# A change to a kernel

A Trainium2 kernel in raw Bass. Each change is traced through the code before it is run; then its result is given, and at the end why.

## The inputs

The reference program's inputs, by name, type and shape:

~~~text
L0_attn_x: float32 [4, 256, 256]
L0_attn_Wq: float32 [128, 256]
L0_attn_Wk: float32 [128, 256]
L0_attn_Wv: float32 [256, 256]
L0_attn_Wog: float32 [256, 256]
L0_attn_Wig: float32 [8, 256]
L0_attn_big: float32 [8]
L0_attn_Wfg: float32 [8, 256]
L0_attn_bfg: float32 [8]
L0_attn_gamma: float32 [8, 32]
L0_attn_Wout: float32 [256, 256]
L0_ffn_router_w: float32 [16, 256]
L0_ffn_expert_bias: float32 [16]
L0_ffn_gate_proj: float32 [16, 256, 224]
L0_ffn_up_proj: float32 [16, 256, 224]
L0_ffn_down_proj: float32 [16, 224, 256]
L1_attn_Wq: float32 [128, 256]
L1_attn_Wk: float32 [128, 256]
L1_attn_Wkg1: float32 [16, 256]
L1_attn_Wkg2: float32 [128, 16]
L1_attn_bkg2: float32 [128]
L1_attn_Wv: float32 [256, 256]
L1_attn_Wg: float32 [256, 256]
L1_attn_bg: float32 [256]
L1_attn_Wo: float32 [256, 256]
L1_ffn_gate_weight: float32 [32, 256]
L1_ffn_gate_up_proj: float32 [32, 192, 256]
L1_ffn_down_proj: float32 [32, 256, 96]
L1_ffn_layer_alpha: float32 []
~~~

## The kernel

This version passes the check below. Parts that the changes do not touch are left out, as marked.

~~~python
import itertools
from contextlib import ExitStack
import concourse.bass as bass
from concourse import mybir
ALU = mybir.AluOpType
ACT = mybir.ActivationFunctionType
F32 = mybir.dt.float32
F32R = mybir.dt.float32r
BF16 = mybir.dt.bfloat16
U32 = mybir.dt.uint32
I32 = mybir.dt.int32
AX_X = mybir.AxisListType.X
P = 128
BANK = 512
def build_kernel(nc, a, out):
    B, S, D = a["x"].shape
    T = B * S
    NT = T // P
    KD = D // P
    TB = S // P
    HALF = NT // 2
    NH0 = 8
    DV0 = D // NH0
    DQ0 = P // NH0
    CAP = 15.0
    EPS_M = 1e-6
    NH1 = 16
    DV1 = D // NH1
    DK1 = P // NH1
    GATE_NORM = 16.0
    KSCALE = 128.0 ** -0.5
    EPS_G = 1e-5
    EPS_LN = 1e-5
    TAU = 0.05
    E0, I0 = a["gateup0"].shape[0], a["gateup0"].shape[2] // 2
    PAIR, QUAD = 2, 4
    E1, I1 = a["gateup1"].shape[0] * QUAD, a["gateup1"].shape[2] // 2 // QUAD
    V0, O0, Q0, K0, IG0, FG0 = 0, D, 2 * D, 2 * D + P, 2 * D + 2 * P, 2 * D + 2 * P + 32
    W0C = FG0 + 32
    V1, G1, Q1, K1, Z1 = 0, D, 2 * D, 2 * D + P, 2 * D + 2 * P
    W1C = Z1 + P
    with ExitStack() as ctx:
        def sb(name, shape, dt=F32):
            return ctx.enter_context(nc.sbuf_tensor(name, shape, dt))
        def sem(name):
            return ctx.enter_context(nc.semaphore(name))
        PS = ctx.enter_context(nc.psum_tensor("PS", [P, 8, BANK], F32))
        def bank(n):
# ... lines 49 to 54 stand in the diff
        ident = sb("ident", [P, P])
        identb = sb("identb", [P, P], BF16)
        futb = sb("futb", [P, P], BF16)
        zb = sb("zb", [P, BANK], BF16)
        head_masks = sb("head_masks", [P, 4])
        gate_b = sb("gate_b", [P, 2])
        gate_bs = sb("gate_bs", [P, 2])
        gamma = sb("gamma", [P, KD])
        bias_r0 = sb("bias_r0", [P, E0])
        alpha = sb("alpha", [P, 1])
        bkg = sb("bkg", [P, 1])
        bg = sb("bg", [1, D])
        wkg2 = sb("wkg2", [16, P])
        iota_e = sb("iota_e", [P, E1])
        first8 = sb("first8", [P, 8])
        sums = sb("sums", [P, E0 + E1 + NH1])
        wr_sum = sums[:, 0:E0 + E1]
        head_sum = sums[:, E0 + E1:E0 + E1 + NH1]
        block2 = sb("block2", [P, 2, 2 * NH1])
        sel0 = sb("sel0", [P, B * NH0], F32R)
        rep1 = sb("rep1", [P, 8, P], F32R)
        earlier = sb("earlier", [P, P], BF16)
# ... lines 77 to 84 stand in the diff
        XL = sb("XL", [P, KD, T], F32R)
        HTH, HTL = XH, XL
        OGATE = sb("OGATE", [P, NT, D])
        HC = sb("HC", [P, NT, D])
        QT = sb("QT", [P, T])
        LT = QT[0:2 * (E0 + E1), :]
        VXC = NT * NH0 * (DV0 + 1)
        FA_WORDS = KD * T + KD * W0C + VXC + DV0 + 2 * T + KD * D + 2 * BANK
        SQ = sb("SQ", [P, 4, D])
        FA = sb("FA", [P, FA_WORDS])
        at = 0
        def take(n):
            nonlocal at
            at += n
            return FA[:, at - n:at]
        XT = take(KD * T).rearrange("p (k t) -> p k t", k=KD)
        W0T = take(KD * W0C).rearrange("p (k n) -> p k n", k=KD)
        VXF = take(VXC + DV0)
        VX = VXF[:, 0:VXC].rearrange("p (t h v) -> p t h v", t=NT, h=NH0)
        KTE = take(T)
        KTO = take(T)
        AOT = take(2 * BANK).rearrange("p (n c) -> p n c", n=2)
        WO0T = take(KD * D).rearrange("p (k n) -> p k n", k=KD)
        at = 0
        DEC = take(T)
        KT = take(T)
        STATE = take(2 * T).rearrange("p (s t) -> p s t", s=2)
        QS = take(2 * T).rearrange("p (s t) -> p s t", s=2)
        OT = take(KD * T).rearrange("p (k t) -> p k t", k=KD)
        GLA_WORDS = at
        packed_at = FA[:, 0:NT * E0 * TOP0].rearrange("p (t e k) -> p t e k", t=NT, e=E0)
        packed_sum = FA[:, 512:512 + NT * TOP0]
        packed_off = FA[:, 576:576 + E0]
        passed = FA[0:1, 1024:1024 + TABLE * E0].rearrange("p (i e) -> p i e", i=TABLE)
# ... lines 119 to 127 stand in the diff
        MD = 2 * D
        SLOT = 2 * MG + 2 * MD
        EW3 = sb("EW3", [P, 2 * SLOT + max(2 * KD * W0C, 2 * KD * T)], F32R)
        RA = EW3[:, 2 * SLOT:]
        W3 = EW3[:, 0:3 * SLOT].rearrange("p (s c) -> p s c", s=3)
        W0H = RA[:, 0:KD * W0C].rearrange("p (k n) -> p k n", k=KD)
        W0L = RA[:, KD * W0C:2 * KD * W0C].rearrange("p (k n) -> p k n", k=KD)
        VTH = RA[:, 0:KD * T].rearrange("p (k t) -> p k t", k=KD)
        VTL = RA[:, KD * T:2 * KD * T].rearrange("p (k t) -> p k t", k=KD)
        DR = D + E0
        WO0H = sb("WO0H", [P, KD, DR], F32R)
        WO0L = sb("WO0L", [P, KD, DR], F32R)
        W1T = XB[:, :, :].rearrange("p t d -> p (t d)")[:, 0:KD * W1C].rearrange("p (k n) -> p k n", k=KD)
        W1H = sb("W1H", [P, KD, W1C], F32R)
        W1L = sb("W1L", [P, KD, W1C], F32R)
        WO1T = HC[:, 0:KD, :]
        WO1H = sb("WO1H", [P, KD, D], F32R)
        WO1L = sb("WO1L", [P, KD, D], F32R)
        WRT = sb("WRT", [P, KD, E0 + E1])
        WRC = E0 + E1
        WRS = sb("WRS", [P, KD, 2 * WRC], F32R)
        GI = sb("GI", [P, S])
        GF = sb("GF", [P, S])
        slots_f = GI[:, 0:NT * TOP0]
        ranked = GF[:, 0:HALF * E0 * TOP0].rearrange("p (t e k) -> p t e k", t=HALF, e=E0)
        etiles, elast, efirst = [GI[:, NT * TOP0 + n * E0:NT * TOP0 + (n + 1) * E0] for n in range(3)]
        NL = sb("NL", [P, S])
        AS = sb("AS", [P, S])
        MX = sb("MX", [P, S])
        rolled = NL[:, 0:P]
        NMH = sb("NMH", [P, S], F32R)
        NML = sb("NML", [P, S])
# ... lines 160 to 178 left out
        EQ = sb("EQ", [P, NT, E1])
# ... lines 180 to 183 left out
        slots, packed = [tix[:].rearrange("p t k -> p (t k)")[:, c:c + NT * TOP0] for c in (0, NT * TOP0)]
# ... lines 185 to 191 left out
        round_mark = sb("round_mark", [P, 3])
# ... lines 193 to 224 left out
        packed_ready = sem("packed_ready")
# ... lines 226 to 273 left out
        gu_done = sem("gu_done")
        sil_done = sem("sil_done")
        h_ready = sem("h_ready")
        ht_done = sem("ht_done")
        hhi_done = sem("hhi_done")
        hlo_done = sem("hlo_done")
        dn_done = sem("dn_done")
        g_mm = sem("g_mm")
        g_read = sem("g_read")
        kg_abs = sem("kg_abs")
        kg_ln = sem("kg_ln")
        kg_log_sigmoid = sem("kg_log_sigmoid")
        dec_ready = sem("dec_ready")
        z_ready = sem("z_ready")
        vt_mm = sem("vt_mm")
        vt_hi = sem("vt_hi")
        vt_lo = sem("vt_lo")
        og_mm = sem("og_mm")
        og_silu = sem("og_silu")
        vr_mm = sem("vr_mm")
        d1_done = sem("d1_done")
        s_done = sem("s_done")
        qs_done = sem("qs_done")
        qs_last = sem("qs_last")
        o_mm = sem("o_mm")
        qs_used = sem("qs_used")
        zero_set = sem("zero_set")
        xg_zero = sem("xg_zero")
        mask_ready = sem("mask_ready")
        rank_mm = sem("rank_mm")
        slots_ready = sem("slots_ready")
        tables_ready = sem("tables_ready")
# ... lines 306 to 312 stand in the diff
        sx_lo = sem("sx_lo")
        sgu_done = sem("sgu_done")
        ssil_done = sem("ssil_done")
        sh_ready = sem("sh_ready")
        sht_done = sem("sht_done")
        shh_done = sem("shh_done")
        shl_done = sem("shl_done")
# ... lines 320 to 325 stand in the diff
            def link(self, ins):
                ins.then_inc(self.s, 1)
                self.n += 1
                self.eng.wait_ge(self.s, self.n)
            def mark(self, ins):
                ins.then_inc(self.s, 1)
                self.n += 1
                return self.n
            def need(self, n):
                self.eng.wait_ge(self.s, n)
        def y_bank(t):
            return bank((2, 3, 4, 5, 6, 7, 0, 1)[t])
        def col(ap, n):
            return ap.unsqueeze(2).broadcast_to([P, ap.shape[1], n])
        def wait_past(eng, s, count):
            if not isinstance(count, int) or count > 0:
                eng.wait_ge(s, count)
        def wait_x(eng, n, t):
            before = (n - 1) * (NT // 2)
            if t // 2 % 2:
                eng.wait_ge(x_act, NT + before + 2 * (t // 4) + t % 2 + 1)
            else:
                eng.wait_ge(x_dve, before + 2 * (t // 4) + t % 2 + 1)
        class Moe:
            def __init__(self, n, E, I, pair, parts, chunks, top):
                self.n, self.E, self.I, self.pair, self.parts = n, E // (pair * parts), I * pair, pair, parts
                self.group = pair * parts
                self.top = top
                self.units = NT
                self.total = self.E * self.units
                self.body = 2 * self.units
                self.IC = chunks
                self.IP = self.I * parts // chunks
# ... lines 359 to 366 left out
            def buffers(self, par):
# ... lines 368 to 374 left out
                else:
                    g = [FA[:, 0:n], RA[:, 0:n], RA[:, n:2 * n]]
                    d = [FA[:, GLA_WORDS:GLA_WORDS + self.dcols], RA[:, 2 * n:2 * n + self.dcols],
# ... lines 378 to 420 left out
        def _(sp):
            sp.dma_start(XT, a["xT"].rearrange("(k p) t -> p k t", p=P)).then_inc(ld_xt, 16)
            sp.dma_start(W0T, a["w0T"].rearrange("(k p) n -> p k n", p=P)).then_inc(ld_w0, 16)
            consts = [(ident[:], a["ident"]), (identb[:], a["identb"]), (futb[:], a["futb"]),
                      (head_masks[:], a["head_masks"]), (gate_b[:], a["gate_b"]), (gamma[:], a["gamma"]),
                      (bias_r0[:], a["bias_r0"]), (alpha[:], a["alpha"]), (bkg[:], a["bkg"]), (bg[:], a["bg"]),
# ... lines 427 to 435 left out
            def load_expert(m, e, par, free_at):
# ... lines 437 to 440 left out
                sp.dma_start(land_g.rearrange("p (k c) -> p k c", k=KD),
                             gate_up[bass.ds(e, 1)].rearrange("o (k p) i -> p (o k) i", p=P)
                             ).then_inc(ld_exp[par], 16)
                sp.dma_start(land_d.rearrange("p (c d) -> p c d", d=D),
                             src[bass.ds(e, 1)].rearrange("o (c p) d -> p (o c) d", p=m.IP)
# ... lines 446 to 459 left out
        def _(pool):
# ... lines 461 to 471 left out
            ch.link(pool.memset(round_mark[:], 0.0))
# ... lines 473 to 483 left out
            def split_expert(m, par, loaded, free_at, ordinal):
# ... lines 485 to 487 left out
                pool.tensor_tensor(round_mark[:, 0:1], round_mark[:, 1:2], round_mark[:, 2:3], ALU.add)
# ... lines 489 to 498 left out
            for e in range(3):
                if e == 2:
                    pool.wait_ge(vo_mm, NT)
                split_expert(m, e, loads * (e // 2 + 1), None, e)
            pool.tensor_tensor(round_mark[:, 0:1], round_mark[:, 1:2], round_mark[:, 2:3], ALU.add).then_inc(gu_split, 3)
            ch.n += 6
            for t in range(NT):
                pool.wait_ge(hc_ready, t + 1)
                pool.tensor_tensor(OGATE[:, t, :], OGATE[:, t, :], HC[:, t, :], ALU.mult).then_inc(og_ready, 1)
            split(BGH, BGL, bg[:]).then_inc(w_split, 1)
            chained = ch.n - 6
            pool.wait_ge(xg_zero, 16)
            for t in range(NT):
                if t % HALF == 0:
                    pool.wait_ge(slots_ready, t // HALF + 1)
                pool.wait_ge(x_act, t + 1)
                for k in range(TOP0):
                    n = t * TOP0 + k
                    pool.indirect_dma_start(
                        out=xg, out_offset=bass.IndirectOffsetOnAxis(ap=slots[:, n:n + 1], axis=0),
                        in_=XB[:, t, :], in_offset=None).then_inc(scattered, 16)
            pool.wait_ge(tables_ready, 1)
            for e in range(3, m.E):
                free_at = pool.value_load(tiles_to[0:1, e - 3:e - 2], min_val=1, max_val=SLOT_TILES)
                g, gh, gl, d, dh, dl = m.slot(e)
                pool.wait_ge(ld_exp[e % 2], loads * (e // 2 + 1))
                pool.wait_ge(sgu_done, free_at)
                pool.tensor_tensor(round_mark[:, 0:1], round_mark[:, 1:2], round_mark[:, 2:3], ALU.add)
                pool.tensor_scalar(gh, g, 1.0, 0.0, ALU.mult, ALU.add).then_inc(pool_chain, 1)
                pool.wait_ge(pool_chain, chained + 2 * e + 1)
                pool.tensor_tensor(gl, g, gh.bitcast(F32), ALU.subtract).then_inc(gu_split, 1)
                pool.wait_ge(tiles_done, free_at)
                pool.tensor_tensor(round_mark[:, 0:1], round_mark[:, 1:2], round_mark[:, 2:3], ALU.add)
# ... lines 532 to 548 stand in the diff
            pool.wait_ge(q_ready, 4)
            g, gh, gl, d, dh, dl = m.buffers(0)
            done = chained + 2 * EB[1]
            for v in range(DV1):
                pool.wait_ge(s_done, v + 1)
                if v >= 2:
                    pool.wait_ge(qs_used, v - 1)
                c = slice(BANK if v == DV1 - 1 else 0, T)
                pool.tensor_tensor(QS[:, v % 2, c], STATE[:, v % 2, c], QT[:, c], ALU.mult).then_inc(qs_done, 1)
                if v == 1:
                    pool.wait_ge(ld_exp[0], had + loads)
                    pool.tensor_scalar(gh, g, 1.0, 0.0, ALU.mult, ALU.add).then_inc(pool_chain, 1)
                if v == 3:
                    pool.tensor_scalar(dh, d, 1.0, 0.0, ALU.mult, ALU.add).then_inc(pool_chain, 1)
                if v in (5, 7):
                    pool.wait_ge(pool_chain, done + 1)
                    c = slice((v - 5) // 2 * m.gcols // 2, (v - 3) // 2 * m.gcols // 2)
                    pool.tensor_tensor(gl[:, c], g[:, c], gh[:, c].bitcast(F32), ALU.subtract)
                if v == 9:
                    pool.wait_ge(pool_chain, done + 2)
                    pool.tensor_tensor(dl, d, dh.bitcast(F32), ALU.subtract).then_inc(exp_split, 1)
            pool.wait_ge(weights_ready, 2)
            split_expert(m, 1, had + loads, None, EB[1] + 1)
            with pool.Fori(1, m.E // 2) as i:
                for par in range(2):
                    split_expert(m, par, i * loads + (had + loads),
                                 i * m.body + (UB[1] + (par + 1) * m.units - m.body), i * 2 + (EB[1] + par))
        @block.scalar
        def _(act):
            ch = Counter(act, act_chain)
            warmed = itertools.count()
            def warm(func):
                c = next(warmed)
                act.activation(act_scratch[:, c:c + 1], ident[:, 0:1], func)
            act.wait_ge(ld_xt, 16)
            for k in range(KD):
                act.activation(XH[:, k, :], XT[:, k, :], ACT.Copy).then_inc(xt_hi, 1)
            act.wait_ge(v_centred, 1)
            act.activation(W0H[:, :, V0:V0 + D], W0T[:, :, V0:V0 + D], ACT.Copy).then_inc(w0v_hi, 1)
            act.wait_ge(gate_bias, 1)
            act.wait_ge(gate_mm, 1)
            act.activation(GI[:], bank(0)[:, 0:S], ACT.Tanh, bias=gate_bs[:, 0:1], scale=1.0 / CAP).then_inc(tanh_done, 1)
            act.wait_ge(zero_set, 1)
# ... lines 592 to 597 stand in the diff
            act.wait_ge(qk_mm, 2)
            for hf in range(2):
                act.activation(QT[:, hf * BANK:(hf + 1) * BANK], bank(2 + hf), ACT.Copy).then_inc(q_ready, 1)
            act.wait_ge(ones_set, 1)
            for t in range(NT):
                act.wait_ge(vo_mm, t + 1)
                act.activation(VX[:, t, :, 0:DV0], bank(6 + t % 2)[:, 0:D].rearrange("p (h v) -> p h v", h=NH0), ACT.Copy)
                act.activation(OGATE[:, t, :], bank(6 + t % 2)[:, D:2 * D], ACT.Sigmoid).then_inc(vo_done, 1)
            act.wait_ge(nl_ready, 1)
            act.activation(NL[:], NL[:], ACT.Exp).then_inc(floor_ready, 1)
            act.wait_ge(at_ready, 1)
            def square(t):
                act.wait_ge(hc_ready, t + 1)
                if t >= 4:
                    act.wait_ge(sq_read, t - 3)
                act.activation(SQ[:, t % 4, :], HC[:, t, :], ACT.Square).then_inc(sq_done, 1)
            def turned_hi(p):
                act.wait_ge(tp_done, p + 1)
                act.activation(HTH[:, :, 2 * p * P:(2 * p + 2) * P], bank(p % 2).rearrange("p (k c) -> p k c", k=KD), ACT.Copy
                               ).then_inc(hi_done, 1)
            def half_x(f):
                for t in range(f * HALF, (f + 1) * HALF):
                    act.wait_ge(lg_ready, t + 1)
                    act.activation(XB[:, t, :], y_bank(t)[:, 0:D], ACT.Identity, bias=nb[:, t:t + 1],
                                   scale=rstd[:, t:t + 1]).then_inc(x_act, 1)
            def half_rstd(f):
                tiles = slice(f * HALF, (f + 1) * HALF)
                act.wait_ge(ln_var, f + 1)
                act.activation(rstd[:, tiles], rv[:, tiles], ACT.Sqrt).then_inc(ln_rstd, 1)
            for u in range((B + 1) * NH0):
                b, h = u // NH0, u % NH0
                if b < B:
                    act.wait_ge(r_ready, u + 1)
# ... lines 631 to 667 left out
                        act.activation(dst[:, t, :], bank(4 + t // 2)[:, (t % 2) * D:(t % 2 + 1) * D], ACT.Identity,
                                       bias=nb[:, t:t + 1], scale=rstd[:, t:t + 1]).then_inc(x_act, 1)
                warm(ACT.Exp)
            def evacuate_logits():
                act.wait_ge(rt_mm, 1)
                act.activation(LT[:, 0:BANK], bank(0)[0:2 * WRC, :], ACT.Copy).then_inc(lt_read, 1)
            def router_exp(n, E):
                act.wait_ge(rt_max, n + 1)
                act.activation(PR[:, :, 0:E], LG[:, :, 0:E], ACT.Exp).then_inc(rt_exp, 1)
                warm(ACT.Silu)
            def moe_act(m):
                IP, I = m.IP, m.I
                def silu(pos, u, j):
                    s, q = (pos * m.parts + j) % 2, m.part(u, j)
                    act.wait_ge(gu_done, q + 1)
                    wait_past(act, h_ready, q - 1)
                    act.activation(SIL[:, s, 0:I], bank(s)[:, 0:I], ACT.Silu).then_inc(sil_done, 1)
                def hi(pos, u):
                    s = pos % 2
                    act.wait_ge(ht_done, u + 1)
                    wait_past(act, dn_done, u - 1)
                    act.activation(EHH[0:IP, s, 0:m.IC * P], bank(2 + s)[0:IP, 0:m.IC * P], ACT.Copy).then_inc(hhi_done, 1)
                run_units(act, m, silu, [(hi, 1)])
            room = xg.rearrange("(n p) d -> n p d", p=P)
            rows = {}
            row_regs = [act.alloc_register(f"row{j}") for j in range(ROWS_AT_ONCE)]
            def load_tile(i):
                if i % ROWS_AT_ONCE == 0:
                    act.load(row_regs, tile_rows[0:1, i:i + ROWS_AT_ONCE])
                    for j, reg in enumerate(row_regs):
                        rows[i + j] = act.snap(reg, min_val=0, max_val=E0 * NT - 1)
                act.dma_start(XG[:, i % 4, :], room[bass.ds(rows[i], 1)].rearrange("o p d -> p (o d)")
# ... lines 700 to 705 stand in the diff
                def tokens_hi(i):
                    act.wait_ge(sx_tp, i + 1)
                    c = slice((i % 8) * P, (i % 8 + 1) * P)
                    act.activation(XH[:, :, c], bank(2 + i % 2)[:, 0:D].rearrange("p (k c) -> p k c", k=KD), ACT.Copy
                                   ).then_inc(sx_hi, 1)
                act.wait_ge(tables_ready, 1)
                act.wait_ge(scattered, 16 * NT * TOP0)
                for i in range(3):
                    load_tile(i)
                tokens_hi(0)
                for i in range(N + 3):
                    if i + 1 < N:
                        tokens_hi(i + 1)
                    if i + 3 < N:
                        if i >= 1:
                            act.wait_ge(sx_tp, i)
                        load_tile(i + 3)
                    if i < N:
                        act.wait_ge(sgu_done, i + 1)
                        if i >= 2:
                            act.wait_ge(sh_ready, i - 1)
                        act.activation(SIL[:, i % 2, 0:I], bank(i % 2)[:, 0:I], ACT.Silu).then_inc(ssil_done, 1)
                    if 0 <= i - 1 < N:
                        v = i - 1
                        act.wait_ge(sht_done, v + 1)
                        if v >= 2:
                            act.wait_ge(tiles_done, v - 1)
                        act.activation(EHH[0:IP, v % 2, 0:IC * P], bank(4 + v % 2)[0:IP, 0:IC * P], ACT.Copy
                                       ).then_inc(shh_done, 1)
                    if 0 <= i - 3 < N:
                        store_tile(i - 3)
                    if 0 <= i - 2 < N:
                        v = i - 2
                        act.wait_ge(tiles_done, v + 1)
                        if v >= 4:
                            act.wait_ge(yg_st[v % 4], 16 * (v // 4))
                        act.activation(YO[:, v % 4, :], bank(6 + v % 2)[:, 0:D], ACT.Copy).then_inc(y_evac, 1)
            def layernorm_pairs(dst, hi):
                warm(ACT.Sqrt)
                for p in range(NT // 2):
# ... lines 746 to 748 left out
                    if p % 2:
                        act.wait_ge(ln_bias, LN_BASE[1] + p + 1)
                        for t in (2 * p, 2 * p + 1):
                            act.activation(dst[:, t, :], XB[:, t, :], ACT.Identity, bias=nb[:, t:t + 1],
# ... lines 753 to 767 left out
            act.activation(t3[:, :, 0:TOP0], t1[:, :, 0:TOP0], ACT.Exp).then_inc(rt_exp, 1)
# ... lines 769 to 809 left out
            layernorm(2, XB)
# ... lines 811 to 816 left out
        def _(dve):
            ch = Counter(dve, dve_chain)
            dve.memset(zb[:], 0.0).then_inc(zb_set, 1)
            dve.memset(EQ[:], 0.0).then_inc(zero_set, 1)
# ... lines 821 to 892 left out
            def early_guess():
                dve.wait_ge(sq_read, HALF)
                ch.link(dve.tensor_scalar(early, early, NH0 / D, EPS_M, ALU.mult, ALU.add))
                ch.link(dve.tensor_scalar(early_scale.bitcast(I32), early.bitcast(I32), -0.5, 1597463007.0, ALU.mult, ALU.add))
# ... lines 897 to 943 left out
            def half_picks(f):
# ... lines 945 to 953 left out
                shape = [P, HALF, E0, TOP0]
                with nc.allow_low_precision(reason="the picks are zero or one"):
                    ch.link(dve.tensor_tensor(picks[:, tiles], iota_e[:, 0:E0].unsqueeze(1).unsqueeze(3).broadcast_to(shape),
                                              tif[:, tiles, 0:TOP0].unsqueeze(2).broadcast_to(shape), ALU.is_equal))
                    dve.tensor_reduce(chosen[:, f * HALF * E0:(f + 1) * HALF * E0].rearrange("p (t e) -> p t e", t=HALF),
                                      picks[:, tiles], AX_X, ALU.add).then_inc(mask_ready, 1)
            def half_slots(f):
                n, shape = HALF * TOP0, [P, HALF, E0, TOP0]
                dve.wait_ge(rank_mm, f + 1)
                ranks = bank(2 + f)[:, 0:HALF * E0].rearrange("p (t e) -> p t e", t=HALF)
                ch.link(dve.tensor_tensor(ranked, picks[:, f * HALF:(f + 1) * HALF], ranks.unsqueeze(3).broadcast_to(shape),
# ... lines 965 to 968 left out
            def dispatch_constants():
                dve.memset(onesb, 1.0)
                dve.tensor_scalar(room_first, iota_e[0:1, 0:E0], float(T), None, ALU.mult)
# ... lines 972 to 974 left out
                ch.link(dve.tensor_scalar(tile_no[:, E1:TABLE], iota_e[0:1, 0:TABLE - E1], float(E1), None, ALU.add))
# ... lines 976 to 1093 left out
            def route1():
# ... lines 1095 to 1098 left out
                f8 = first8[:].unsqueeze(1).broadcast_to([P, NT, 8])
# ... lines 1100 to 1107 left out
            def combine(m, i):
# ... lines 1109 to 1115 left out
                each = lambda x: x[:, :, 0:k].unsqueeze(2).broadcast_to(shape)
                eq = EQ[:].rearrange("p t e -> p (t e)")[:, 0:NT * (e1 - e0) * k].rearrange(
# ... lines 1118 to 1120 left out
                if i % 3 == 0:
                    ins = dve.tensor_tensor(eq, iota_e[:, e0:e1].unsqueeze(1).unsqueeze(3).broadcast_to(shape),
# ... lines 1123 to 1129 left out
            def moe_dve(m):
                I, IP = m.I, m.IP
                W = I // m.pair
                def gate_up(pos, u, part):
# ... lines 1134 to 1138 left out
                    for j in range(m.pair):
# ... lines 1140 to 1142 left out
                        else:
                            round_ = (u - (UB[m.n] + pos)) // m.units
                            c = CW[:, t, bass.ds(round_ * m.group + e, 1)]
# ... lines 1146 to 1153 left out
                    c = slice(0, m.IC * P)
                    dve.tensor_tensor(EHL[0:IP, s, c], bank(2 + s)[0:IP, c], EHH[0:IP, s, c].bitcast(F32),
                                      ALU.subtract).then_inc(hlo_done, 1)
                run_units(dve, m, gate_up, [(lo, 1)], lambda slot: combine(m, 3 + slot))
                ch.need(combined[0])
            def tile_tables():
                counts = bank(3)[:, HALF * E0:(HALF + 1) * E0]
                big = float(1 << 23)
                ch.link(dve.tensor_scalar(etiles, counts, 63.25, 1.0 / P, ALU.add, ALU.mult))
                ch.link(dve.tensor_scalar(etiles, etiles, big, None, ALU.add))
                ch.link(dve.tensor_scalar(etiles, etiles, -big, 1.0, ALU.add, ALU.max))
                ch.link(dve.tensor_tensor_scan(elast, etiles, etiles, 0.0, ALU.add, ALU.max))
                dve.tensor_tensor(efirst, elast, etiles, ALU.subtract)
                shape = [1, TABLE, E0]
                dve.wait_ge(w_split, 5)
                dve.tensor_scalar(room_left, etiles[0:1, :], -1.0, float(NT), ALU.mult, ALU.add)
                ch.link(dve.tensor_tensor(passed, elast[0:1, :].unsqueeze(1).broadcast_to(shape),
                                          tile_no[:].unsqueeze(2).broadcast_to(shape), ALU.is_le))
                dve.tensor_reduce(tile_no_f, passed, AX_X, ALU.add)
                ch.link(dve.tensor_copy(tiles_to, elast[0:1, :]))
                ch.link(dve.tensor_scalar(tile_needs, tile_no_f, E0 - 1.0, 1.0, ALU.min, ALU.add))
                ch.link(dve.tensor_tensor(passed, passed, room_left.unsqueeze(1).broadcast_to(shape), ALU.mult))
                ch.link(dve.tensor_reduce(row_f, passed, AX_X, ALU.add))
                ch.link(dve.tensor_tensor(row_f, row_f, tile_no[:], ALU.add))
                dve.tensor_scalar(tile_rows, row_f, E0 * NT - 1.0, None, ALU.min).then_inc(tables_ready, 1)
            def pack_slots():
                shape = [P, NT, E0, TOP0]
                ch.link(dve.scalar_tensor_tensor(out=packed_off, in0=iota_e[:, 0:E0], scalar=-float(NT), in1=efirst,
                                                 op0=ALU.mult, op1=ALU.add))
                ch.link(dve.tensor_scalar(packed_off, packed_off, float(P), None, ALU.mult))
                ch.link(dve.tensor_tensor(packed_at, picks,
                                          packed_off.unsqueeze(1).unsqueeze(3).broadcast_to(shape), ALU.mult))
# ... lines 1186 to 1192 stand in the diff
                    dve.wait_ge(sx_hi, i + 1)
                    c = slice((i % 8) * P, (i % 8 + 1) * P)
                    dve.tensor_tensor(XL[:, :, c], bank(2 + i % 2)[:, 0:D].rearrange("p (k c) -> p k c", k=KD),
                                      XH[:, :, c].bitcast(F32), ALU.subtract).then_inc(sx_lo, 1)
                tokens_lo(0)
                for i in range(N + 1):
                    if i + 1 < N:
                        tokens_lo(i + 1)
                    if i < N:
                        dve.wait_ge(ssil_done, i + 1)
                        if i >= 2:
                            dve.wait_ge(sht_done, i - 1)
                        dve.tensor_tensor(HH[:, i % 2, 0:I], SIL[:, i % 2, 0:I], bank(i % 2)[:, I:2 * I], ALU.mult
                                          ).then_inc(sh_ready, 1)
                    if i >= 1:
                        v = i - 1
                        dve.wait_ge(shh_done, v + 1)
                        dve.tensor_tensor(EHL[0:IP, v % 2, 0:IC * P], bank(4 + v % 2)[0:IP, 0:IC * P],
                                          EHH[0:IP, v % 2, 0:IC * P].bitcast(F32), ALU.subtract).then_inc(shl_done, 1)
            def combine_tokens(dst, lo, hi):
# ... lines 1213 to 1221 stand in the diff
                                ins.then_inc(back_used, 1)
                            else:
                                ch.link(ins)
                        dve.wait_ge(back_used, t + 1)
                        stats = ch.mark(dve.bn_stats(st[:, t, :], XB[:, t, :]))
                    ch.need(stats)
                    for t in (2 * p, 2 * p + 1):
                        ins = dve.bn_aggr(mv[:, t, :], st[:, t, :])
                    ch.link(ins)
                    ch.link(dve.tensor_scalar(rv[:, two], mv[:, two, 1], EPS_LN, None, ALU.add))
                    dve.reciprocal(rv[:, two], rv[:, two]).then_inc(ln_var, 1)
                    dve.wait_ge(ln_rstd, LN_BASE[1] + p + 1)
                    dve.scalar_tensor_tensor(out=nb[:, two], in0=mv[:, two, 0], scalar=-1.0, in1=rstd[:, two],
                                             op0=ALU.mult, op1=ALU.mult).then_inc(ln_bias, 1)
                    if p % 2 == 0:
                        for t in (2 * p, 2 * p + 1):
                            dve.tensor_scalar(dst[:, t, :], XB[:, t, :], mv[:, t, 0:1], rstd[:, t:t + 1], ALU.subtract,
                                              ALU.mult).then_inc(x_dve, 1)
                    dve.wait_ge(hi_done, NT // 2 + p + 1)
                    ap = lambda x: x[:, :, p * 2 * P:(p + 1) * 2 * P].rearrange("p k (t c) -> p t k c", t=2)
                    for t in range(2):
                        ins = dve.tensor_tensor(ap(lo)[:, t], bank(p).rearrange("p (t k c) -> p t k c", t=2, k=KD)[:, t],
                                                ap(hi).bitcast(F32)[:, t], ALU.subtract)
                    ins.then_inc(lo_done, 1)
            dve.wait_ge(slots_ready, 2)
            dve.tensor_tensor(t1[:, :, 0:TOP0], top[:, :, 0:TOP0], top[:, :, 0:1].broadcast_to([P, NT, TOP0]),
                              ALU.subtract).then_inc(rt_max, 1)
            tile_tables()
            pack_slots()
            dve.wait_ge(rt_exp, 1)
            normalise(t2, t3, TOP0, None).then_inc(weights_ready, 1)
            dve.wait_ge(weights_ready, 1)
            sparse_dve()
            combine_tokens(XA, XL, XH)
            for hf in range(2):
                dve.wait_ge(g_mm, 3 + hf)
                dve.tensor_scalar(KG[:, hf * BANK:(hf + 1) * BANK], bank(6 + hf), bkg[:, 0:1], None,
                                  ALU.add).then_inc(g_read, 1)
            halves = [slice(hf * BANK, (hf + 1) * BANK) for hf in range(2)]
            for hf in range(2):
                dve.wait_ge(g_read, hf + 1)
                kg = KG[:, halves[hf]]
                dve.scalar_tensor_tensor(out=KGL[:, halves[hf]], in0=kg, scalar=-1.0, in1=kg, op0=ALU.mult,
                                         op1=ALU.max).then_inc(kg_abs, 1)
            def value_lo(k, b0):
                for hf in range(2):
                    dve.wait_ge(vt_hi, 2 * k + hf + 1)
                    c = slice(hf * BANK, (hf + 1) * BANK)
                    dve.tensor_tensor(VTL[:, k, c], bank(b0 + hf), VTH[:, k, c].bitcast(F32), ALU.subtract
                                      ).then_inc(vt_lo, 1)
            value_lo(0, 0)
            for hf in range(2):
                dve.wait_ge(kg_ln, hf + 1)
                kg = KG[:, halves[hf]]
                dve.scalar_tensor_tensor(out=kg, in0=kg, scalar=0.0, in1=KGL[:, halves[hf]], op0=ALU.min,
                                         op1=ALU.subtract).then_inc(kg_log_sigmoid, 1)
            def kv_product(v):
                dve.wait_ge(vr_mm, v + 1)
                dve.tensor_tensor(spread_v(v), KT, spread_v(v), ALU.mult).then_inc(d1_done, 1)
            spread_v = lambda v: PS[:, 2 * (v % 2):2 * (v % 2) + 2, :].rearrange("p k c -> p (k c)")
# ... lines 1282 to 1287 stand in the diff
                    kv_product(v)
                if v == LATE_VALUES_AT:
                    value_lo(1, 6)
                dve.wait_ge(d1_done, v + 1)
                if v >= 2:
                    dve.wait_ge(qs_done, v - 1)
                dve.tensor_tensor_scan(STATE[:, v % 2, :], DEC, spread_v(v), 0.0, ALU.mult, ALU.add
                                       ).then_inc(s_done, 1)
            for c in range(2):
                dve.tensor_copy(rolled[:, c * 64:(c + 1) * 64], ident[:, (1 - c) * 64:(2 - c) * 64])
            dve.wait_ge(s_done, DV1)
            dve.wait_ge(qs_used, DV1 - 2)
            dve.tensor_tensor(QS[:, (DV1 - 1) % 2, 0:BANK], STATE[:, (DV1 - 1) % 2, 0:BANK], QT[:, 0:BANK], ALU.mult
                              ).then_inc(qs_last, 1)
            dve.wait_ge(qs_used, DV1)
            ch.link(dve.tensor_copy(OT[:, 1, BANK:2 * BANK], bank(7)))
            dve.tensor_tensor(OSQ[1][:, BANK:2 * BANK], OT[:, 1, BANK:2 * BANK], OT[:, 1, BANK:2 * BANK], ALU.mult
                              ).then_inc(osq_dve, 1)
            dve.wait_ge(osq_sum, 1)
            head_var(1, NH1, EPS_G, bank(5)[:, 0:NT * NH1].rearrange("p (t h) -> p t h", t=NT))
            for p in range(NT // 2):
                dve.wait_ge(o_mm, p + 1)
                o = bank(p).rearrange("p (t v h) -> p t h v", t=2, v=DV1)
                for t in range(2):
                    ins = dve.tensor_tensor(OGATE[:, 2 * p + t, :].rearrange("p (h v) -> p h v", h=NH1), o[:, t],
                                            OGATE[:, 2 * p + t, :].rearrange("p (h v) -> p h v", h=NH1), ALU.mult)
                    ins.then_inc(og_ready, 1)
            apply_rstd(1, NH1)
            lo_parts(2, HTL, HTH)
            layernorm(2, XB, y_done, lambda p: NT + 2 * p + 2)
            lo_parts(3, XL, XH)
            softmax(1, E1)
            route1()
# ... lines 1321 to 1328 left out
        def _(pe):
# ... lines 1330 to 1374 left out
            def decays(u):
# ... lines 1376 to 1379 left out
                sel = sel0[:, n:n + 1].broadcast_to([P, P])
                pe.matmul(r[:, 0:3 * P], sel, NMD[:], start=True, stop=False, skip_group_check=True)
                own = r.rearrange("p (n c) -> p n c", c=P)[:, 0:3:2, :]
                pe.matmul(own, identb[:], futb[:].unsqueeze(1).broadcast_to([P, 2, P]), start=False, stop=True,
# ... lines 1384 to 1423 left out
            def fold_products():
# ... lines 1425 to 1428 left out
                one = VXF[:, DV0:DV0 + 1].broadcast_to([P, P])
# ... lines 1430 to 1452 left out
            def ranks(f):
# ... lines 1454 to 1458 left out
                taken = lambda t: chosen[:, t * E0:(t + 1) * E0].unsqueeze(1)
                pe.matmul(out[:, 0:HALF * E0], earlier[:], chosen[:, first * E0:(first + HALF) * E0], start=True, stop=False,
                          skip_group_check=True)
                for t in range(first + HALF - 1 + more):
                    at = max(t + 1 - first, 0)
                    n = HALF + more - at
                    pe.matmul(tiles(at, n), onesb, taken(t).broadcast_to([P, n, E0]), start=False, stop=False,
                              skip_group_check=True)
                pe.matmul(tiles(0, HALF), onesb[0:1, :], room_first.unsqueeze(1).broadcast_to([1, HALF, E0]), start=False,
# ... lines 1468 to 1534 left out
            def moe_pe(m):
                I, IP, IC = m.I, m.IP, m.IC
                base = UB[m.n]
                residual(XB)
# ... lines 1539 to 1567 left out
            def sparse_pe():
                m, N = MOES[0], SLOT_TILES
# ... lines 1570 to 1578 left out
                def look_up(i):
                    needs[i] = pe.value_load(tile_needs[0:1, i:i + 1], min_val=1, max_val=m.E)
                    pars[i] = (needs[i] + 2) % 3
                def gate_up(i):
# ... lines 1583 to 1586 left out
                    wh, wl = [W3[:, bass.ds(pars[i], 1), c:c + MG].rearrange("p o (k c) -> p (o k) c", k=KD)
# ... lines 1588 to 1596 left out
                def down(i):
# ... lines 1598 to 1602 left out
                    dh, dl = [W3[0:IP, bass.ds(pars[i], 1), c:c + MD].rearrange("p o (c d) -> p (o c) d", c=IC)
# ... lines 1604 to 1676 left out
            def output_gate(t):
# ... lines 1678 to 1685 left out
                if t % 2:
                    for part in (BGH, BGL):
                        ins = pe.matmul(b, rep1[0:1, 0, 0:1].broadcast_to([1, P]),
                                        part.unsqueeze(1).broadcast_to([1, 2, D]), start=False, stop=True,
# ... lines 1690 to 1736 left out
            transposes(3, XB, lambda t: wait_x(pe, 2, t))
            router(3, E0, E1)
            moe_pe(MOES[1])
def kernel(**inputs):
# ... lines 1741 to 1744 left out
    B, S, D = g["L0_attn_x"].shape
    P = 128
# ... lines 1747 to 1772 left out
    def rowsof(v):
        return np.ascontiguousarray(np.broadcast_to(v, (P,) + v.shape))
    wv1 = g["L1_attn_Wv"].reshape(NH1, DV1, D).transpose(1, 0, 2).reshape(D, D)
    arrays = {
        "x": g["L0_attn_x"],
        "xT": g["L0_attn_x"].reshape(B * S, D).T,
        "w0T": np.concatenate([g["L0_attn_Wv"], g["L0_attn_Wog"], g["L0_attn_Wq"], g["L0_attn_Wk"],
                               np.tile(g["L0_attn_Wig"], (4, 1)), np.tile(g["L0_attn_Wfg"], (4, 1))]).T,
        "wo0T": g["L0_attn_Wout"].T,
        "w1T": np.concatenate([wv1, g["L1_attn_Wg"], g["L1_attn_Wq"], g["L1_attn_Wk"],
                               np.tile(g["L1_attn_Wkg1"], (8, 1))]).T,
        "wo1T": g["L1_attn_Wo"].T,
        "wrT": np.concatenate([g["L0_ffn_router_w"], g["L1_ffn_gate_weight"]]).T,
        "gate_b": np.stack([np.tile(g["L0_attn_big"], P // NH0), np.tile(g["L0_attn_bfg"], P // NH0)], 1),
        "gamma": g["L0_attn_gamma"].reshape(D // P, P).T,
# ... lines 1788 to 1790 left out
        "bg": g["L1_attn_bg"].reshape(1, D),
        "wkg2T": g["L1_attn_Wkg2"].T,
# ... lines 1793 to 1817 left out
~~~

## The check

Each version is built for the chip and then run in the instruction-level simulator with its race detector on. The run must end, and the outputs must be finite and agree with the reference within bounds. A version can fail by a data race, a semaphore race, a deadlock, NaN or inf, wrong values, a read of memory that it has not written, or a refusal by the build. The simulator fills memory that was never written with NaN and refuses most reads of bytes that still belong to an earlier tile. The race detector takes semaphore waits and drains, with what follows from them, as order. Queue order serves between TensorE's matmuls and transposes, except in the row-tile case below; on another engine it does not order a compute instruction's write after an earlier compute instruction's read, whatever the distance. It also counts as data races, when nothing orders them, two engines on one PSUM bank and 32-partition quadrant, reads included; two matmuls from different row tiles of one tiling mode into one bank and quadrant; and two Pool instructions in which different Q7 cores both read or both write the same 16 partitions, the cores being counted from each operand's start partition. A wait on an engine's compute instruction covers its earlier compute instructions. Most reads of SBUF or PSUM bytes last written under another tensor's name are refused, padding included.

## Change 1, to the kernel above

~~~diff
--- before.py
+++ after.py
@@ -49,6 +49,7 @@
             return PS[:, n, :]
         TOP0 = 4
         SLOT_TILES = (T * TOP0 - E0) // P + E0
+        FEWEST = T * TOP0 // P
         TABLE = 48
         xg = nc.dram_tensor("xg", (E0 * T, D), F32).ap()
         yg = nc.dram_tensor("yg", (SLOT_TILES * P, D), F32).ap()
@@ -77,8 +78,8 @@
         tile_no = sb("tile_no", [1, TABLE])
         chosen, onesb = zb[:, 0:NT * E0], zb[:, NT * E0:NT * E0 + P]
         room_first = zb[0:1, NT * E0 + P:NT * E0 + P + E0]
-        tile_needs, tiles_to, tile_rows = [bg[:, c:c + n].bitcast(I32)
-                                           for c, n in ((0, TABLE), (TABLE, E0), (TABLE + E0, TABLE))]
+        tile_needs, tiles_to, tile_rows, stores_to = [
+            bg[:, c:c + n].bitcast(I32) for c, n in ((0, TABLE), (TABLE, E0), (TABLE + E0, TABLE), (2 * TABLE + E0, 2))]
         XA = sb("XA", [P, NT, D])
         XB = sb("XB", [P, NT, D])
         XH = sb("XH", [P, KD, T], F32R)
@@ -119,9 +120,10 @@
         tile_no_f = FA[0:1, 1024 + TABLE * E0:1024 + TABLE * E0 + TABLE]
         room_left = FA[0:1, 1856:1856 + E0]
         row_f = FA[0:1, 1920:1920 + TABLE]
+        fours = FA[0:1, 1984:1985]
         XG = FA[:, 2048:3072].rearrange("p (s d) -> p s d", s=4)
         YO = FA[:, 3072:4096].rearrange("p (s d) -> p s d", s=4)
-        GT = FA[:, 4096:4096 + 20 * D].rearrange("p (s d) -> p s d", s=20)
+        BACK = [FA[:, c:c + 4 * D].rearrange("p (s d) -> p s d", s=4) for c in (4096, 5120, 6144, 7168, 8192, 0, 1024)]
         OSQ = [SQ[:].rearrange("p a d -> p (a d)"), QS[:, 0, :]]
         KG, KGL = OT[:, 0, :], OT[:, 1, :]
         MG = KD * 2 * I0
@@ -306,7 +308,7 @@
         scattered = sem("scattered")
         xg_ld = [sem(f"xg_ld{i}") for i in range(4)]
         yg_st = [sem(f"yg_st{i}") for i in range(4)]
-        back_ld = [sem(f"back_ld{i}") for i in range(5)]
+        back_ld = [sem(f"back_ld{i}") for i in range(len(BACK))]
         gu_split = sem("gu_split")
         sx_tp = sem("sx_tp")
         sx_hi = sem("sx_hi")
@@ -320,6 +322,8 @@
         tiles_done = sem("tiles_done")
         y_evac = sem("y_evac")
         back_used = sem("back_used")
+        stored_to = sem("stored_to")
+        yg_zero = sem("yg_zero")
         class Counter:
             def __init__(self, eng, s):
                 self.eng, self.s, self.n = eng, s, 0
@@ -532,17 +536,23 @@
                 pool.tensor_scalar(dh, d, 1.0, 0.0, ALU.mult, ALU.add).then_inc(pool_chain, 1)
                 pool.wait_ge(pool_chain, chained + 2 * e + 2)
                 pool.tensor_tensor(dl, d, dh.bitcast(F32), ALU.subtract).then_inc(exp_split, 1)
+            pool.wait_ge(packed_ready, 1)
+            most = [16 * len(range(r, SLOT_TILES, 4)) for r in (0, 3)]
+            stores = [pool.value_load(stores_to[0:1, n:n + 1], min_val=16, max_val=most[n]) for n in range(2)]
             for r in range(4):
-                pool.wait_ge(yg_st[r], 16 * len(range(r, SLOT_TILES, 4)))
-            pool.wait_ge(packed_ready, 1)
+                pool.wait_ge(yg_st[r], stores[r // 3])
+                pool.tensor_tensor(round_mark[:, 0:1], round_mark[:, 1:2], round_mark[:, 2:3], ALU.add
+                                   ).then_inc(stored_to, 1)
+                pool.wait_ge(stored_to, r + 1)
             for t in range(NT):
-                if t >= 5:
-                    pool.wait_ge(back_used, t - 4)
+                if t >= len(BACK):
+                    pool.wait_ge(back_used, t - len(BACK) + 1)
                 for k in range(TOP0):
                     n = t * TOP0 + k
                     pool.indirect_dma_start(
-                        out=GT[:, n % 20, :], out_offset=None, in_=yg,
-                        in_offset=bass.IndirectOffsetOnAxis(ap=packed[:, n:n + 1], axis=0)).then_inc(back_ld[t % 5], 16)
+                        out=BACK[t % len(BACK)][:, k, :], out_offset=None, in_=yg,
+                        in_offset=bass.IndirectOffsetOnAxis(ap=packed[:, n:n + 1], axis=0)
+                        ).then_inc(back_ld[t % len(BACK)], 16)
             m = MOES[1]
             had = loads * (EB[1] // 2)
             pool.wait_ge(tiles_done, SLOT_TILES)
@@ -592,6 +602,9 @@
             act.dma_start(xg.rearrange("(n p) d -> p n d", p=P),
                           EQ[:].rearrange("p t e -> p (t e)").unsqueeze(1).broadcast_to([P, E0 * NT, D])
                           ).then_inc(xg_zero, 16)
+            act.dma_start(yg[FEWEST * P:, :].rearrange("(n p) d -> p n d", p=P),
+                          EQ[:].rearrange("p t e -> p (t e)").unsqueeze(1).broadcast_to([P, SLOT_TILES - FEWEST, D])
+                          ).then_inc(yg_zero, 16)
             ch.link(act.activation(GF[:], bank(1)[:, 0:S], ACT.Tanh, bias=gate_bs[:, 1:2], scale=1.0 / CAP))
             ch.link(act.activation(GF[:], GF[:], ACT.Exp, scale=-CAP))
             act.activation(GF[:], GF[:], ACT.Ln, bias=1.0).then_inc(soft_done, 1)
@@ -700,6 +713,8 @@
                               ).then_inc(xg_ld[i % 4], 16)
             def store_tile(i):
                 act.wait_ge(y_evac, i + 1)
+                if i == FEWEST:
+                    act.wait_ge(yg_zero, 16)
                 act.dma_start(yg[i * P:(i + 1) * P, :], YO[:, i % 4, :]).then_inc(yg_st[i % 4], 16)
             def sparse_act():
                 I, IP, IC, N = MOES[0].I, MOES[0].IP, MOES[0].IC, SLOT_TILES
@@ -1186,7 +1201,15 @@
                 ch.link(dve.tensor_reduce(packed_sum.rearrange("p (t k) -> p t k", t=NT),
                                           packed_at.rearrange("p t e k -> p t k e"), AX_X, ALU.add))
                 ch.link(dve.tensor_tensor(packed_sum, packed_sum, slots_f, ALU.add))
-                dve.tensor_copy(packed, packed_sum).then_inc(packed_ready, 1)
+                dve.tensor_copy(packed, packed_sum)
+                last = elast[0:1, E0 - 1:E0]
+                big = float(1 << 23)
+                ch.link(dve.tensor_scalar(fours, last, 1.6, 0.25, ALU.add, ALU.mult))
+                ch.link(dve.tensor_scalar(fours, fours, big, None, ALU.add))
+                ch.link(dve.tensor_scalar(fours, fours, -big, 16.0, ALU.add, ALU.mult))
+                dve.tensor_copy(stores_to[:, 0:1], fours)
+                dve.tensor_scalar(stores_to[:, 1:2], fours, 16.0 * len(range(3, SLOT_TILES, 4)), None, ALU.min
+                                  ).then_inc(packed_ready, 1)
             def sparse_dve():
                 I, IP, IC, N = MOES[0].I, MOES[0].IP, MOES[0].IC, SLOT_TILES
                 def tokens_lo(i):
@@ -1213,9 +1236,9 @@
                 for p in range(NT // 2):
                     two = slice(2 * p, 2 * p + 2)
                     for t in (2 * p, 2 * p + 1):
-                        dve.wait_ge(back_ld[t % 5], 16 * TOP0 * (t // 5 + 1))
+                        dve.wait_ge(back_ld[t % len(BACK)], 16 * TOP0 * (t // len(BACK) + 1))
                         for k in range(TOP0):
-                            ins = dve.scalar_tensor_tensor(out=XB[:, t, :], in0=GT[:, (t * TOP0 + k) % 20, :],
+                            ins = dve.scalar_tensor_tensor(out=XB[:, t, :], in0=BACK[t % len(BACK)][:, k, :],
                                                            scalar=t2[:, t, k:k + 1], in1=XB[:, t, :], op0=ALU.mult,
                                                            op1=ALU.add)
                             if k == TOP0 - 1:
@@ -1282,6 +1305,8 @@
             dve.wait_ge(k_ready, 4)
             kv_product(0)
             dve.wait_ge(dec_ready, 2)
+            for r in range(4):
+                dve.wait_ge(yg_st[r], 16 * len(range(r, SLOT_TILES, 4)))
             ch.link(dve.memset(DEC.rearrange("p (b s) -> p b s", b=B)[:, :, 0:1], 0.0))
             for v in range(DV1):
                 if v > 0:
~~~

### Trace

1. Hunks in order.
 - `FEWEST = T * TOP0 // P`, a constant.
 - `bg` gains a fourth int32 view, `stores_to`, 2 words.
 - `fours`, one word of FA at 1984. GT, 20 slots at FA 4096, becomes BACK, seven 4-slot buffers.
 - `back_ld` grows from 5 to 7; `stored_to` and `yg_zero` are new.
 - Pool: waits on `yg_st` at loaded counts instead of the full counts; gathers go through BACK.
 - ACT: a zero DMA into the tail of yg, and a wait on `yg_zero` at store 32.
 - DVE: computes `stores_to`; `packed_ready` moves to its last instruction; combine reads BACK; four full `yg_st` waits stand before the DEC memset.

2. Sizes. QT is two banks wide, so T=1024 and NT=8. VX evacuation puts 2D in one bank, and EQ's NT*E1 words stand for one row of D: D=256, KD=2, E1=32. TABLE - E1 = 16 is read from `iota_e[..]`, and `passed` up to 1792, `tile_no_f` to 1840 and `room_left` at 1856 fit E0=16. SLOT_TILES = 4080//128 + 16 = 47. FEWEST = 32. `stores_to` is bg words 112 to 113 of 256, clear of `tile_rows` (64 to 111).

3. Is the loaded count right? `last` is the cumulative number of tiles in use. Each expert has at least one and the sum of the ceilings is at least 4096/128, so `last` is 32 to 47. `fours` = round((last+1.6)/4)*16. last=32: 8.4 gives 8, 128. last=33: 8.65 gives 9. last=35: 9.15 gives 9. last=36: 9.4 gives 9. last=37: 9.65 gives 10. last=47: 12.15 gives 12, 192. This is ceil(last/4), never a tie. Residues 0, 1, 2 have 12 stores each (0..44, 1..45, 2..46) and residue 3 has 11. `stores[r // 3]` takes index 0 for r=0..2 and 1 for r=3, which is clamped to 176. `most` is [192, 176]. No wait asks for more than will come, and each covers every tile below `last`.

4. Does an intermediate DMA count mix two stores? The Trainium skill's DMA page warns that two transfers in flight on one semaphore can fill each other's count. Store i+4 follows `act.wait_ge(y_evac, i + 5)`, and the evacuation of i+4 follows `act.wait_ge(yg_st[v % 4], 16 * (v // 4))`, which for v=i+4 demands every earlier store of that residue. One store per semaphore is in flight, so 16n means exactly the first n.

5. Are the table bytes ready when Pool loads them? bg was last read by the split of `bg[:]`, and `dve.wait_ge(w_split, 5)` precedes the bg writes. `fours` is written three times, each linked, then read by `tensor_copy` and the min form. Operands are [1,1] on partition 0, fp32 in and int32 out. `packed_ready` is on the final instruction, and a wait on it covers the earlier copy to `packed` as well. Pool waits for it before both `value_load` and the gathers.

6. The gather's target space. BACK[0..4] is 4096 to 9215, precisely GT's old range. BACK[5] is 0 to 1023 and BACK[6] 1024 to 2047, over `packed_at`, `packed_sum`, `packed_off`, `passed`, `tile_no_f`, `room_left`, `row_f` and `fours`. All are DVE scratch whose last reader is at or before the `packed_ready` instruction. XG and YO, 2048 to 4095, stay untouched, so tail tiles may go on using them.

7. Could an expert landing area in FA still be in use when gathers start earlier? The lines placing layer 0's landing are left out. Tile last-1 belongs to expert 15, and its store is among those waited for, so the last expert's split is complete, as before.

8. Reuse: t=7 takes BACK[0] after `back_used` >= 1, which follows DVE's last read for t=0. Its `back_ld[0]` target is 16*4*2 = 128; the first 64 were waited for at t=0 before `back_used` rose. Middle trip t=5: BACK[5], target 64. No two groups overlap on one semaphore.

9. Later writers of 0 to 2047: DEC and KT. The DEC exponential depends on `kg_log_sigmoid`, which DVE issues after `combine_tokens`. KT's writer is left out. If it is ACT after `layernorm_pairs`, the wait for pair 3's `ln_bias` follows the combine of t=6 and 7; this stays a residual doubt.

10. Who now protects YO? STATE lies on 2048 to 4095, so the scans overwrite it. Formerly the gathers waited for all 47 stores and DVE for the gathers; now tail stores may still be reading YO. The four added DVE waits demand 192, 192, 192, 176 before the first scan, which closes it. ACT issues those stores without waiting on anything after the combine, so no cycle arises.

11. Banks and XH/XL with the earlier combine. The layer-norm transposes come later in TensorE's program than the sparse matmuls, and hi and lo writes wait on them. Tiles 45 and 46 are evacuated from banks 6 and 7 by ACT before its layer-norm work. If TensorE takes `hi_done` before refilling those banks, the evacuations are covered; the TensorE lines are left out.

12. The zero DMA. It follows `act.wait_ge(zero_set, 1)`, and reads 256 zero words per partition repeated 15 times. yg rows 4096 to 6015 are 15*128. Shapes agree, and a source may repeat. Stores 32 to 46 write the same rows after `act.wait_ge(yg_zero, 16)`. EQ's next visible write is in `combine` of the second MoE, behind the DVE waits for stores 32 and on, hence behind `yg_zero`.

13. Does the gather race with tail stores? `packed` maps expert e to `efirst`, so every row read is below last*128, all stored and waited for. Tail stores write rows from last*128 on. With actual rows the sets are disjoint. If the detector charged the gather with the whole of `in_=yg`, tail stores would be an unordered write. The scatters `out=xg` are comparable: 32 of them are issued with no wait between and only one shared sum, `scattered`. DMAs through one engine are unordered by the Trainium skill's DMA page, so whole-tensor accounting would set them against each other. That points to actual rows, though it does not prove it.

14. Pool loop: each register wait is followed by a `round_mark` add incrementing `stored_to`, and Pool waits on r+1 before the next. This also turns the four waits into completed order before any gather issues, and the repeated writes of `round_mark` are apart.

15. Weighing. Counts, rounding, semaphore use, buffer reuse and YO protection all close on printed lines. The riskiest access is the gather from yg beside live tail stores, closed by `efirst`-based indices and the `yg_st` waits at ceil(last/4); the remaining doubts are whole-tensor accounting of that gather (a data race) and KT's unseen writer. The forecast is a pass, with a data race as the alternative.

Verdict before the run: it passes the check (chance of passing: 69 in 100).

### Result

The version passed the check. It also gave the right result on a Trainium2 chip.

## Why change 1 passed

A near version failed with a data race:

~~~text
RaceCondition: Single-core race (core 0)
WRITE(FA) without proper synchronization with prior op READ(FA) that updates yg_st0 to 192, but this WRITE only waited on yg_st0 >= 176. The prior op is SDMA packets on HWDGE queue of Activation (qActDynamicHW) engines 0,1,2,3,4,5,6,7,8,9,10,11,12,13,14,15 (#93 on engine 0).
Prior Instruction I-2076 : ACT DMACopy wait:S[y_evac]>=45 out=[dt.float32@yg_set+1441792:[[256, 128], [1, 256]]] in=[dt.float32@FA_set+3072:[[9440, 128], [1, 256]]] queue=qActDynamicHW mode=Copy oob_is_err=True cce_op=AluOpType.bypass single_packet=False ant_dge_precooked=True  update:S[yg_st0]+=16
[cut]
~~~

From that version to this one:

~~~diff
--- before.py
+++ after.py
@@ -1306,4 +1306,6 @@
             kv_product(0)
             dve.wait_ge(dec_ready, 2)
+            for r in range(4):
+                dve.wait_ge(yg_st[r], 16 * len(range(r, SLOT_TILES, 4)))
             ch.link(dve.memset(DEC.rearrange("p (b s) -> p b s", b=B)[:, :, 0:1], 0.0))
             for v in range(DV1):
~~~

The place where the near version broke is the reuse of FA words 3072 to 4095. `YO` holds four 256-word slots there, and `STATE`, after DEC and KT, covers 2048 to 4095, so `STATE[:, 1]` lies exactly on `YO`.

Before the change Pool waited for all 47 stores before gathering, and DVE waited for the gathers through `back_ld`. Pool now waits only for the first ceil(last/4) stores on each `yg_st`, enough for the used tiles, so that chain no longer covers the tail stores reading `YO`. The lines that keep it right are the DVE waits `dve.wait_ge(yg_st[r], 16 * len(range(r, SLOT_TILES, 4)))`, at 192, 192, 192 and 176, before the DEC memset and every scan.

The near version lacks just those two lines. Its message names a store reading FA+3072, slot 0, into yg+1441792. That is row 5632, tile 44, which agrees with `y_evac>=45`; it is the twelfth store on `yg_st0`, so 192 was needed and the writer had 176. The writer's own line is cut; it is likely the `tensor_tensor_scan` into `STATE[:, 1]`.

The deciding rule, from the message and the check, is that a compute instruction's write needs a wait covering the earlier read of those bytes by a DMA on ACT's queue. The DMA page agrees: only the full count means that the transfer is done. The version with the waits passed the simulator and gave the right result on a chip; no chip run of the near version is shown.

The trace in hindsight. The forecast was right, and step 10 decided it: it found the tail stores reading `YO` under `STATE` and gave the four wait values. The near run bears out the overlap and the first value, 192 on `yg_st0`; its message does not name the other three.

Step 13 is false in "32 of them are issued with no wait between": `pool.wait_ge(x_act, t + 1)` stands before each group of four scatters, and `slots_ready` is awaited at t=0 and t=4. None of these waits is on `scattered`, so the comparison survives. Step 9's list of later writers of words 0 to 2047 is short: the `buffers` method also names a landing area at `FA[:, 0:n]`, and the lines that decide when it is loaded are left out.

Steps 7, 9 and 11 leaned on left-out lines (layer 0's landing area, the writers of DEC and KT, TensorE's refill of banks 6 and 7). Step 13 inferred how the detector accounts for gathered rows. The pass shows no race reported there in this run; it does not show the hidden lines.

To carry over. When a wait for all stores is narrowed to those whose results are read, find what else relied on the full wait, above all the next writer of the buffer that the remaining stores still read, and check that it is still ordered after those reads, by its own full-count wait as here or through a chain of waits.
